# A change to a kernel

A Trainium2 kernel in raw Bass. Each change is traced through the code before it is run; then its result is given, and at the end why.

## The inputs

From the reference program:

~~~python
kernel_name = 'mk_decoder_preln_d1_seqx_r4_b5a06d'
~~~

The reference program's inputs, by name, type and shape:

~~~text
x: float32 [8, 256, 512]
ctx_1024: float32 [8, 256, 256]
fside_BxSx2_0: float32 [8, 256, 2]
L0_attn_wqkv: float32 [1536, 512]
L0_attn_wg: float32 [512, 512]
L0_attn_wo: float32 [512, 512]
L0_attn_gn_weight: float32 [8]
L0_attn_gn_bias: float32 [8]
L0_xattn_Wq: float32 [512, 512]
L0_xattn_Wkv: float32 [256, 1024]
L0_xattn_Wout: float32 [512, 512]
L0_xattn_bout: float32 [512]
L0_ffn_gate_w: float32 [8, 512]
L0_ffn_expert_fc1: float32 [8, 352, 512]
L0_ffn_expert_fc2: float32 [8, 352, 512]
L0_ffn_expert_proj: float32 [8, 512, 352]
L0_ffn_shared_fc1: float32 [1408, 512]
L0_ffn_shared_fc2: float32 [1408, 512]
L0_ffn_shared_proj: float32 [512, 1408]
L0_ffn_shared_gate_w: float32 [1, 512]
~~~

## The kernel

This version passes the check below. Parts that the changes do not touch are left out, as marked.

~~~python
from contextlib import ExitStack
import concourse.bass as bass
import numpy as np
from concourse import mybir
FP32 = mybir.dt.float32
FP32R = mybir.dt.float32r
FP16 = mybir.dt.float16
BF16 = mybir.dt.bfloat16
I32 = mybir.dt.int32
ALU = mybir.AluOpType
ACT = mybir.ActivationFunctionType
AX = mybir.AxisListType
P = 128
B, S, C = 8, 256, 512
NT = B * S // P
TB = S // P
# ... lines 17 to 821 left out
                first_low(0, 1)
                for n in range(2):
                    first_sum(1, n)
                    first_low(1, n)
            for a, value in ((two, 2.0), (power, -0.5)):
                nc.gpsimd.memset(a[:, :], value).then_inc(pads, 1)
            for which in range(2):
                nc.gpsimd.memset(fix[:, which, :], 1.0 - which).then_inc(pads, 1)
            pool.wait_ge(pads, 4)
            pool.sem_inc(zl_done, 1)
            pool.sem_inc(ret_done, 2)
            pool.sem_inc(y_done, 1)
            for t, read, done in ((0, tile_var, tile_rstd), (1, var_done, rstd_done)):
                pool.wait_ge(read, 1)
                nc.gpsimd.tensor_tensor(rstd[:, t:t + 1], var[:, t:t + 1], power[:, :], ALU.pow).then_inc(done, 1)
            for c in range(4):
                rotated(c, 0)
            root(1)
            with pool.Fori(0, B - 2) as b:
                body(b)
            body(B - 2)
            last_body(B - 1)
    return held
def cross_attention(nc, X, Wa, Wb, first, csT, wb_dram, ctx_dram, bout_dram, pack_dram, ident, held, final, lead, ws_dram, gate_dram, const_dram, tri_dram):
    VW = 32
    HP = XH // 2
    with ExitStack() as mem:
        def sb(name, shape, dt=FP32):
            return mem.enter_context(nc.sbuf_tensor("b_" + name, shape, dt))
        def sem(name):
            return nc.alloc_semaphore("b_" + name)
        wh, wl = Wa[:, 0:3, :], Wa[:, 3:6, :]
        qT, kT = (Wb[:, 2 * n:2 * n + 2, :].rearrange("p a (m s) -> p (a m) s", s=S) for n in range(2))
        xh = sb("xh", [P, KT, S], FP32R)
        xn = sb("xn", [P, TB, C])
        ch, cl = sb("ch", [P, CKT, S], FP32R), sb("cl", [P, CKT, S], FP32R)
        xl = sb("xl", [P, KT, S], FP32R)
        craw = sb("craw", [P, CKT, S])
        pf = sb("pf", [P, 8, TB * S])
        vp = sb("vp", [P, TB * XH, VW])
        at = sb("at", [P, 2, S])
        attn = sb("attn", [P, TB, C])
        ah, al = xh, xl
        vn = sb("vn", [P, TB, C])
        ac = sb("ac", [P, 2, 2, S])
        with nc.sbuf_tensor("b_bs", [P, 2, 2, S], FP32) as bs:
            pass
        lo = sb("lo", [P, 2, 2, S], FP32R)
        hi = sb("hi", [P, 2, 2, S], FP32R)
        bout = sb("bout", [P, C])
        st, mv = sb("st", [P, TB, 6]), sb("mv", [P, TB, 2])
        var, rstd, spare, power = sb("var", [P, TB]), sb("rstd", [P, TB]), sb("spare", [P, 1]), sb("power", [P, 1])
        zero = sb("zero", [P, 1])
        fst, fm = sb("fst", [P, TB, 6]), sb("fm", [P, TB, 2])
        fmean, fvar, frstd = final
        mx = sb("mx", [P, TB, XH])
        nm = sb("nm", [P, TB, P])
        mT = sb("mT", [32, 2, S], FP32R)
        rs = sb("rs", [P, TB * 4])
        raw = sb("raw", [P, 2048])
        def pb(name, shape):
            return mem.enter_context(nc.psum_tensor("b_" + name, shape, FP32))
        rt = pb("rt", [P, 4, 512])
        av = pb("av", [P, 512])
        nat = pb("nat", [P, 512])
        gm = pb("gm", [P, 2, 512])
        raw_in, bout_in, ctx_in = sem("raw_in"), sem("bout_in"), first.ctx_in
        presets, dve_own = sem("presets"), sem("dve_own")
        wh_done, wl_done = sem("wh_done"), sem("wl_done")
        hi_out, lo_out = [sem("hi_out0"), sem("hi_out1")], [sem("lo_out0"), sem("lo_out1")]
        ready, chunk_in = sem("ready"), first.chunk_in
        var_done, rstd_done, xn_done = sem("var_done"), sem("rstd_done"), sem("xn_done")
        ch_done, cl_done, fvar_done, frstd_done = sem("ch_done"), sem("cl_done"), sem("fvar_done"), sem("frstd_done")
        gm_mm, gm_read = [sem("gm_mm0"), sem("gm_mm1")], [sem("gm_read0"), sem("gm_read1")]
        xh_done, ah_done = sem("xh_done"), sem("ah_done")
        summed, rh_done, rl_done = sem("summed"), sem("rh_done"), sem("rl_done")
        v_read, bias_added = sem("v_read"), sem("bias_added")
        row_mm, mx_done, nm_done = sem("row_mm"), sem("mx_done"), sem("nm_done")
        mt_mm, mt_done, m_moved = sem("mt_mm"), sem("mt_done"), [sem("m_moved0"), sem("m_moved1")]
        st_mm, e_done, av_done, at_done, nat_done, attn_done = (
# ... lines 902 to 919 stand in the diff
            total, per = 0, 0
            for m, use in enumerate(ORDER):
                if m % 2 == place % 2:
                    more, done = ahead - use[0] // T + (m <= place), int(use[1] in AHEAD)
                    if isinstance(g, int):
                        total += max(min(g + more, B) - done, 0)
                    else:
                        total, per = total + more - done, per + 1
            return total if isinstance(g, int) else g * per + total
        def due(i, live, step):
            return [d for d in live if i - d * T == step]
        def pairs(i, live, lag):
            return [(d, i - d * T - lag) for d in live if 0 <= i - d * T - lag < HP]
        def quads(i, live, lag):
            return [(d, (i - d * T - lag) // 2) for d in live if 0 <= i - d * T - lag < HP and (i - d * T - lag) % 2 == 0]
        def bodies(engine, run):
            run(-1, (1,))
            run(0, (0, 1))
            run(1, (-1, 0, 1))
            with engine.Fori(2, B - 1) as b:
                run(b, (-2, -1, 0, 1))
            run(B - 1, (-2, -1, 0))
            run(B, (-2, -1))
            run(B + 1, (-2,))
        def over(engine):
            for what in ("q", "v"):
                engine.wait_ge(gm_read[BANK[what, 1]], uses(B - 1, what, 1))
        def fresh(g):
            return isinstance(g, int) and g <= 0
        def second(g):
            return isinstance(g, int) and g == 1
        @block.sync
        def _(sp):
            def context(g):
                sp.wait_ge(cl_done, g - 1)
                sp.dma_start(craw[:, :, :], ctx_dram[g, :, :, :]).then_inc(ctx_in, 16)
            def rotated_out(g, n):
                which, c = n // 2, n % 2
                for split, done, out, terms in ((hi, rh_done, hi_out, ((0, 2), (0, 1))[which]), (lo, rl_done, lo_out, ((1,), (2,))[which])):
                    sp.wait_ge(done, g * 4 + (n - 3))
                    sp.sem_inc(ready, 1)
                    for x in terms:
                        sp.dma_start(pack_dram[g, which, x * XD:(x + 1) * XD, :, c, :].rearrange("(r i) h s -> (i h) r s", r=2),
                                     as_f32(split[:, :, c, :])).then_inc(out[c], 16)
            def chunk(g, f):
                c = f // 2
                if f % 2 == 0 and not fresh(g):
                    sp.wait_ge(hi_out[c], g * 64)
                    sp.sem_inc(ready, 1)
                    sp.wait_ge(lo_out[c], g * 32)
                    sp.sem_inc(ready, 1)
                if fresh(g) and f == 3:
                    sp.wait_ge(cl_done, 1)
                if fresh(g) and f == 2:
                    sp.wait_ge(first.last_out, 48)
                    for n in range(2):
                        sp.wait_ge(gm_read[BANK["v", n]], uses(0, "v", n))
                if not fresh(g):
                    sp.wait_ge(st_mm, (g - 1) * HP + (4 * f + 4))
                first.load_chunk(sp, (kT, qT), pack_dram, g, f)
            def maxima(g, k):
                sp.wait_ge(mt_done, g * 4 + (k + 1))
                for c in range(2):
                    for e in range(2):
                        row = 64 * e + 48 + c
                        sp.dma_start(as_f32(qT[row:row + 1, 4 * k:4 * k + 4, :]),
                                     as_f32(mT[8 * c + e:8 * c + e + 7:2, k % 2, :])).then_inc(m_moved[k % 2], 16)
            def lead_loads():
                over(sp)
                sp.dma_start(lead.wraw[0][:, 1, :], ws_dram[0, :, :]).then_inc(lead.raw_in[0], 16)
                sp.dma_start(lead.graw[:, :, :], gate_dram).then_inc(lead.const_in, 16)
                sp.dma_start(lead.const[:, :], const_dram).then_inc(lead.const_in, 16)
                sp.dma_start(lead.tri[:, :], tri_dram).then_inc(lead.const_in, 16)
                sp.dma_start(lead.wraw[1][:, 1, :], ws_dram[1, :, :]).then_inc(lead.raw_in[1], 16)
            def body(b, live):
                for i in range(T):
                    if isinstance(b, int) and b == B - 1 and i == 1:
                        lead_loads()
                    if isinstance(b, int) and b == 0 and i == 3:
                        sp.dma_start(raw[:, :], wb_dram[2, :, :]).then_inc(raw_in, 16)
                    for k in range(4):
                        for d in due(i, live, 4 * k + 5):
                            maxima(b + d, k)
                    for d in due(i, live, -14):
                        if not (isinstance(b, int) and (b + d + 1 >= B or b + d == 0)):
                            context(b + (d + 1))
                    for n, step in enumerate(SUMS):
                        for d in due(i, live, step + 2):
                            if not fresh(b + d):
                                rotated_out(b + d, n)
                    for f in range(4):
                        for d in due(i, live, 4 * f - 4):
                            if f >= 2 or not fresh(b + d):
# ... lines 1013 to 1017 left out
        def _(pe):
# ... lines 1019 to 1037 left out
            def values(g, q):
                if q == 0:
                    pe.wait_ge(v_read, g + 1)
                if not (fresh(g) and q == 0):
# ... lines 1042 to 1060 left out
            def use(g, what, n, parts):
                bank = BANK[what, n]
                out = gm[:, bank, :]
                a = slice(n % 2 * P, (n % 2 + 1) * P)
                if 0 in parts:
                    earlier = uses(g, what, n) - 1
                    if not (isinstance(earlier, int) and earlier == 0):
                        pe.wait_ge(gm_read[bank], earlier)
                if what == "x":
# ... lines 1070 to 1073 left out
                elif what == "k":
# ... lines 1075 to 1081 left out
                elif what == "q":
                    if n == 0 and 0 in parts:
                        for t in range(TB):
                            pe.wait_ge(gm_read[BANK["x", t]], uses(g, "x", t))
# ... lines 1086 to 1091 left out
                elif what == "v":
                    high, low = (first.ch, first.cl) if fresh(g) else (ch, cl)
# ... lines 1094 to 1097 left out
                elif what == "o":
# ... lines 1099 to 1102 left out
                else:
                    if 0 in parts:
                        pe.wait_ge(wl_done, 1)
                        pe.wait_ge(gm_read[BANK["o", n]], uses(g, "o", n))
# ... lines 1107 to 1109 left out
                if PARTS[what] - 1 in parts:
                    last.then_inc(gm_mm[bank], 1)
            def lead_turn(t):
                pe.wait_ge(lead.xn_done, t + 1)
                if t < 2:
                    for n in range(2):
                        pe.wait_ge(gm_read[BANK["w", n]], uses(B - 2, "w", n))
# ... lines 1117 to 1121 left out
            def body(b, live):
                for i in range(T):
                    if isinstance(b, int) and b == 0 and i == 0:
                        for n in range(2):
                            use(0, "v", n, (0, 1))
                    for d, p in pairs(i, live, 0):
                        rows(b + d, p)
                    for d, p in pairs(i, live, LAGS):
                        logits(b + d, p)
                    for d, q in quads(i, live, LAGV + 1):
                        turn_values(b + d, q)
                    for k in range(4):
                        for d in due(i, live, 4 * k + 4):
                            turn_maxima(b + d, k)
                        for d in due(i, live, 4 * k + 5):
                            pe.wait_ge(mt_done, (b + d) * 4 + (k + 1))
                    if isinstance(b, int) and b == B and 4 <= i < 8:
                        lead_turn(i - 4)
                    if isinstance(b, int) and b == B and i == 10:
                        pe.wait_ge(lead.xl_done, 4)
                    for d, q in quads(i, live, LAGV):
                        values(b + d, q)
                    for step, what, n, parts in PLAN:
                        for d in due(i, live, step):
                            if not (fresh(b + d) and step < 0):
                                use(b + d, what, n, parts)
            bodies(pe, body)
        @block.vector
        def _(dve):
            def bn_first(g):
                nc.vector.bn_stats(out=st[:, 0, :], in_=X[:, g * TB, :])
            def statistics(g, own):
                own.step(nc.vector.bn_stats(out=st[:, 1, :], in_=X[:, g * TB + 1, :]))
                nc.vector.tensor_copy(spare[:, :], st[:, 0, 0:1])
                for t in range(TB):
                    last = nc.vector.bn_aggr(out=mv[:, t, :], in_=st[:, t, :])
                own.step(last)
                nc.vector.tensor_scalar(var[:, :], mv[:, :, 1], EPS, None, ALU.add).then_inc(var_done, 1)
            def normalize(g, t):
                if t == 0:
                    dve.wait_ge(rstd_done, g)
                last = nc.vector.tensor_scalar(xn[:, t, :], X[:, g * TB + t, :], mv[:, t, 0:1], rstd[:, t:t + 1], ALU.subtract, ALU.mult)
                if t == TB - 1:
                    last.then_inc(xn_done, 1)
            def take(g, what, n):
                bank = BANK[what, n]
                src = gm[:, bank, :]
                a = slice(n % 2 * P, (n % 2 + 1) * P)
                if what in ("x", "o"):
                    high, low, done, ahead = (xh, xl, xh_done, 1) if what == "x" else (ah, al, ah_done, 0)
                    dve.wait_ge(done, g * 2 + (n + 1 - 2 * ahead))
                    nc.vector.tensor_tensor(low[:, :, a], src.rearrange("p (m s) -> p m s", s=P), as_f32(high[:, :, a]), ALU.subtract)\
                        .then_inc(gm_read[bank], 1)
                elif what in ("k", "q"):
                    dve.wait_ge(gm_mm[bank], uses(g, what, n))
                    if not (second(g) and what == "k"):
                        dve.wait_ge(lo_out[n], g * 32 + (-32 if what == "k" else -16))
                    for k, dst in enumerate((ac, bs)):
                        angle = csT[:, k, bass.ts(g, S)].rearrange("p (o s) -> p o s", o=1).to_broadcast([P, 2, S])
                        last = nc.vector.tensor_tensor(dst[:, :, n, :], src.rearrange("p (r s) -> p r s", s=S), angle, ALU.mult)
                    last.then_inc(gm_read[bank], 1)
                elif what == "w":
                    dve.wait_ge(gm_mm[bank], uses(g, what, n))
                    dve.wait_ge(bias_added, g + 1)
                    tile = X[:, g * TB + n, :]
                    nc.vector.tensor_tensor(tile, src, tile, ALU.add).then_inc(gm_read[bank], 1)
            def maximum(g, p):
                dve.wait_ge(row_mm, g * HP + (p + 1))
                nc.vector.tensor_reduce(out=mx[:, :, 2 * p:2 * p + 2].rearrange("p t e -> p e t"),
                                        in_=rt[:, 0:2, :].rearrange("p e (t s) -> p e t s", s=S), op=ALU.max, axis=AX.X).then_inc(mx_done, 1)
            def negate(g, k, own):
                dve.wait_ge(mx_done, g * HP + (4 * k + 5))
                part = mx[:, :, 8 * k:8 * k + 8]
                if fresh(g) and k == 0:
                    dve.wait_ge(presets, 3)
                else:
                    dve.wait_ge(mt_mm, g * 4 + k)
                own.step(nc.vector.tensor_scalar(nm[:, :, 0:8].bitcast(FP32R), part, -1.0, None, ALU.mult))
                nc.vector.scalar_tensor_tensor(out=nm[:, :, 8:16], in0=part, scalar=-1.0, in1=nm[:, :, 0:8],
                                               op0=ALU.mult, op1=ALU.subtract).then_inc(nm_done, 1)
            def group(g, q, own):
                dve.wait_ge(attn_done, g * 8 + (q + 1))
                dve.wait_ge(nat_done, g * 8 + (q + 1))
                src = nat[:, 0:S].rearrange("p (q d) -> p q d", d=VW)
                own.step(nc.vector.reciprocal(rs[:, :], src[:, :, XD]))
                dst = attn[:, :, 64 * q:64 * q + 64].rearrange("p t (h d) -> p t h d", h=4)
                nc.vector.tensor_tensor(dst, src[:, :, 0:XD].rearrange("p (t h) d -> p t h d", t=TB),
                                        rs[:, :].rearrange("p (t h o) -> p t h o", t=TB, o=1).to_broadcast([P, TB, 4, XD]),
                                        ALU.mult).then_inc(attn_done, 1)
            def final_first(g, own):
                for t in range(TB):
                    dve.wait_ge(gm_read[BANK["w", t]], uses(g, "w", t))
                nc.vector.tensor_copy(spare[:, :], st[:, 0, 0:1])
                own.step(nc.vector.bn_stats(out=fst[:, 0, :], in_=X[:, g * TB, :]))
            def final_statistics(g, own):
                own.step(nc.vector.bn_stats(out=fst[:, 1, :], in_=X[:, g * TB + 1, :]))
                nc.vector.tensor_copy(spare[:, :], fst[:, 0, 0:1])
                for t in range(TB):
                    last = nc.vector.bn_aggr(out=fm[:, t, :], in_=fst[:, t, :])
                own.step(last)
                nc.vector.tensor_copy(fmean[:, bass.ts(g, TB)], fm[:, :, 0])
                nc.vector.tensor_scalar(fvar[:, bass.ts(g, TB)], fm[:, :, 1], EPS, None, ALU.add).then_inc(fvar_done, 1)
            PER = 2 + 4 + 8 + 3
            counted = {"n": 0}
            def body(b, live):
                if isinstance(b, int):
                    own = Chain(dve, dve_own, base=counted["n"])
                else:
                    own = Chain(dve, dve_own, PER, b, counted["n"] - 2 * PER)
                for i in range(T):
                    if isinstance(b, int) and b == 0 and i == 10:
                        low_weights()
                    if isinstance(b, int) and b == B:
                        if i == 0:
# ... lines 1236 to 1243 stand in the diff
                        maximum(b + d, p)
                    for k in range(4):
                        for d in due(i, live, 4 * k + 3):
                            negate(b + d, k, own)
                    for d, q in quads(i, live, LAGV + 1):
                        group(b + d, q, own)
                    for d in due(i, live, -16):
                        if not fresh(b + d):
                            bn_first(b + d)
                    for d in due(i, live, -15):
                        if not fresh(b + d):
                            statistics(b + d, own)
                    for t in range(TB):
                        for d in due(i, live, -14 + t):
                            if not fresh(b + d):
                                normalize(b + d, t)
                    if not (isinstance(b, int) and b > B):
                        for d in due(i, live, 45):
                            final_first(b + d, own)
                        for d in due(i, live, 46):
                            final_statistics(b + d, own)
                if isinstance(b, int):
                    counted["n"] += own.n
                else:
                    assert own.n == PER, own.n
                    counted["n"] += (B - 3) * PER
            def lead_shift():
                over(dve)
                dve.wait_ge(frstd_done, 2)
                nc.vector.scalar_tensor_tensor(out=lead.shift_by[:, 0:4], in0=fmean[:, 0:4], scalar=-1.0, in1=frstd[:, 0:4],
                                               op0=ALU.mult, op1=ALU.mult).then_inc(lead.shift_done, 1)
            def lead_low(t):
                dve.wait_ge(lead.xh_done, t + 1)
                at = slice(t * P, (t + 1) * P)
                nc.vector.tensor_tensor(lead.xl[0][:, :, at], gm[:, t % 2, :].rearrange("p (m s) -> p m s", s=P),
                                        as_f32(lead.xh[0][:, :, at]), ALU.subtract).then_inc(lead.xl_done, 1)
            def low_weights():
                dve.wait_ge(wh_done, 1)
                nc.vector.tensor_tensor(wl[:, 2, :], raw[:, :], as_f32(wh[:, 2, :]), ALU.subtract).then_inc(wl_done, 1)
            dve.sem_inc(mx_done, 1)
            bodies(dve, body)
        @block.scalar
        def _(act):
            def take(g, what, n):
                bank = BANK[what, n]
                src = gm[:, bank, :]
                a = slice(n % 2 * P, (n % 2 + 1) * P)
                if what in ("x", "o", "v"):
                    act.wait_ge(gm_mm[bank], uses(g, what, n))
                if what == "x":
                    if n == 0 and not (isinstance(g, int) and g < 3):
                        for t in range(TB):
                            act.wait_ge(gm_mm[BANK["w", t]], uses(g - 3, "w", t))
                    if n == 0 and second(g):
                        act.wait_ge(first.last_out, 48)
                    nc.scalar.copy(xh[:, :, a], src.rearrange("p (m s) -> p m s", s=P)).then_inc(xh_done, 1)
                elif what == "o":
                    if n == 0 and not (isinstance(g, int) and g + 2 >= B):
                        for c in range(2):
                            act.wait_ge(gm_mm[BANK["q", c]], uses(g + 2, "q", c))
                    nc.scalar.copy(ah[:, :, a], src.rearrange("p (m s) -> p m s", s=P)).then_inc(ah_done, 1)
                elif what == "v":
                    if not fresh(g):
                        act.wait_ge(v_read, g)
                    nc.scalar.copy(vn[:, n, :], src).then_inc(gm_read[bank], 1)
            def high_context(g):
                act.wait_ge(ctx_in, g * 16)
                landed = first.craw if second(g) else craw
                nc.scalar.copy(ch[:, :, :], landed[:, :, :]).then_inc(ch_done, 1)
            def high_rows(g, n):
                act.wait_ge(summed, g * 4 + (n - 3))
                if not (second(g) and n < 2):
                    act.wait_ge(hi_out[n % 2], g * 64 + (-32 if n >= 2 else -64))
                nc.scalar.copy(hi[:, :, n % 2, :], ac[:, :, n % 2, :]).then_inc(rh_done, 1)
            def maxima_out(g, k):
                act.wait_ge(mt_mm, g * 4 + (k + 1))
                if not (fresh(g) and k < 2):
                    act.wait_ge(m_moved[k % 2], g * 128 + k // 2 * 64)
                nc.scalar.copy(mT[:, k % 2, :], av[0:32, S:2 * S]).then_inc(mt_done, 1)
            def values_out(g, q):
                act.wait_ge(av_done, g * 8 + (q + 3))
                nc.scalar.copy(at[:, q % 2, :], av[:, 0:S]).then_inc(at_done, 1)
            def exponentials(g, p):
                act.wait_ge(st_mm, g * HP + (p + 1))
                if p % 2 == 0:
                    act.wait_ge(av_done, g * 8 + (p // 2 + 1))
                s = p % 4 * 2
                nc.scalar.activation(pf[:, s:s + 2, :], rt[:, 2:4, :], ACT.Exp, scale=XD ** -0.5, bias=zero[:, :]).then_inc(e_done, 1)
            def lead_normal(t):
                if t == 0:
                    act.wait_ge(lead.shift_done, 1)
                nc.scalar.activation(lead.xn[0][:, t, :], X[:, t, :], ACT.Identity, scale=frstd[:, t:t + 1],
                                     bias=lead.shift_by[:, t:t + 1]).then_inc(lead.xn_done, 1)
            def lead_high(t):
                act.wait_ge(lead.tx_done, t + 1)
                nc.scalar.copy(lead.xh[0][:, :, t * P:(t + 1) * P], gm[:, t % 2, :].rearrange("p (m s) -> p m s", s=P))\
                    .then_inc(lead.xh_done, 1)
            def body(b, live):
                for i in range(T):
                    if isinstance(b, int) and b == 0:
                        if i == 9:
                            act.wait_ge(raw_in, 16)
                            nc.scalar.copy(wh[:, 2, :], raw[:, :]).then_inc(wh_done, 1)
                        if i == 1:
                            for n in range(2):
                                take(0, "v", n)
                    if isinstance(b, int) and b == B:
                        if 1 <= i < 5:
                            lead_normal(i - 1)
                        if 5 <= i < 9:
                            lead_high(i - 5)
# ... lines 1355 to 1362 stand in the diff
                        if not fresh(b + d):
                            high_context(b + d)
                    for d, p in pairs(i, live, LAGS):
                        exponentials(b + d, p)
                    for n, step in enumerate(SUMS):
                        for d in due(i, live, step + 1):
                            if not fresh(b + d):
                                high_rows(b + d, n)
                    for k in range(4):
                        for d in due(i, live, 4 * k + 4):
                            maxima_out(b + d, k)
                    for d, q in quads(i, live, LAGV):
                        values_out(b + d, q)
            act.wait_ge(presets, 2)
            bodies(act, body)
        @block.gpsimd
        def _(pool):
            def root(g):
                pool.wait_ge(var_done, g)
                nc.gpsimd.tensor_tensor(rstd[:, :], var[:, :], power[:, :].to_broadcast([P, TB]), ALU.pow).then_inc(rstd_done, 1)
            def final_root(g):
                pool.wait_ge(fvar_done, g + 1)
                nc.gpsimd.tensor_tensor(frstd[:, bass.ts(g, TB)], fvar[:, bass.ts(g, TB)], power[:, :].to_broadcast([P, TB]), ALU.pow)\
                    .then_inc(frstd_done, 1)
            def low_context(g):
                pool.wait_ge(ch_done, g)
                landed = first.craw if second(g) else craw
                nc.gpsimd.tensor_tensor(cl[:, :, :], landed[:, :, :], as_f32(ch[:, :, :]), ALU.subtract).then_inc(cl_done, 1)
            def sum_rows(g, n):
                use = ROTATED[n]
                pool.wait_ge(gm_read[BANK[use]], uses(g, *use))
                c = n % 2
                nc.gpsimd.tensor_tensor(ac[:, 0, c, :], ac[:, 0, c, :], bs[:, 1, c, :], ALU.subtract)
                nc.gpsimd.tensor_tensor(ac[:, 1, c, :], bs[:, 0, c, :], ac[:, 1, c, :], ALU.add).then_inc(summed, 1)
            def low_rows(g, n):
                pool.wait_ge(rh_done, g * 4 + (n - 3))
                c = n % 2
                nc.gpsimd.tensor_tensor(lo[:, :, c, :], ac[:, :, c, :], as_f32(hi[:, :, c, :]), ALU.subtract).then_inc(rl_done, 1)
            def copy_values(g):
                for t in range(TB):
                    pool.wait_ge(gm_read[BANK["v", t]], uses(g, "v", t))
                if not fresh(g):
                    pool.wait_ge(av_done, g * 8 + 2)
                nc.gpsimd.tensor_tensor(vp[:, :, 0:XD], vn[:, :, :].rearrange("p t (h d) -> p (t h) d", d=XD),
                                        zero[:, :].rearrange("p (a b) -> p a b", b=1).to_broadcast([P, TB * XH, XD]), ALU.add).then_inc(v_read, 1)
            def add_bias(g):
                if not fresh(g):
                    pool.wait_ge(xn_done, g)
                pool.wait_ge(bout_in, 16)
                for t in range(TB):
                    tile = X[:, g * TB + t, :]
                    last = nc.gpsimd.tensor_tensor(tile, tile, bout[:, :], ALU.add)
                last.then_inc(bias_added, 1)
            def lead_split(k):
                pool.wait_ge(lead.raw_in[k], 16)
                raw_k, w_k = lead.wraw[k], lead.w[k]
                nc.gpsimd.tensor_tensor(w_k[:, 0, :], raw_k[:, 1, :], zero[:, :].to_broadcast([P, 3 * C]), ALU.add).then_inc(lead.high_done, 1)
                pool.wait_ge(lead.high_done, k + 1)
                nc.gpsimd.tensor_tensor(w_k[:, 1, :], raw_k[:, 1, :], as_f32(w_k[:, 0, :]), ALU.subtract).then_inc(lead.w_done, 1)
            def body(b, live):
                for i in range(T):
                    if isinstance(b, int) and b == B and i == 0:
                        pool.wait_ge(nm_done, 4 * B)
                        lead_split(0)
                        pool.wait_ge(lead.gwh_done, 1)
                        nc.gpsimd.tensor_tensor(lead.gwl[:, :, :], lead.graw[:, :, :], as_f32(lead.gwh[:, :, :]), ALU.subtract)\
                            .then_inc(lead.gwl_done, 1)
                        lead_split(1)
                    if isinstance(b, int) and b == 0 and i == 6:
                        pool.wait_ge(first.last_out, 48)
                        nc.gpsimd.memset(vp[:, :, :], 0.0).then_inc(presets, 1)
                        pool.wait_ge(presets, 4)
                        nc.gpsimd.memset(vp[:, :, XD:XD + 1], 1.0).then_inc(presets, 1)
                    for d in due(i, live, -16):
                        if not fresh(b + d):
                            low_context(b + d)
                    for d in due(i, live, -15):
                        if not fresh(b + d):
                            root(b + d)
                    if not (isinstance(b, int) and b > B):
                        for d in due(i, live, 47):
                            final_root(b + d)
                    for n, step in enumerate(SUMS):
                        for d in due(i, live, step + 1):
                            if not fresh(b + d):
                                low_rows(b + d, n)
                        for d in due(i, live, step):
                            if not fresh(b + d):
                                sum_rows(b + d, n)
                    for d in due(i, live, 1):
                        add_bias(b + d)
                    for d in due(i, live, 9):
# ... lines 1455 to 2251 left out
~~~

## The check

Each version is built for the chip and then run in the instruction-level simulator with its race detector on. The run must end, and the outputs must be finite and agree with the reference within bounds. A version can fail by a data race, a semaphore race, a deadlock, NaN or inf, wrong values, a read of memory that it has not written, or a refusal by the build. The simulator fills memory that was never written with NaN and refuses most reads of bytes that still belong to an earlier tile.

## Change 1, to the kernel above

~~~diff
--- before.py
+++ after.py
@@ -902,18 +902,16 @@
             sem(k) for k in ("st_mm", "e_done", "av_done", "at_done", "nat_done", "attn_done"))
         block = mem.enter_context(nc.Block())
         T, LAGS, LAGV = 16, 8, 11
-        PLAN = [(32, "w", 1, (0, 1)), (33, "w", 1, (2,)), (34, "w", 1, (3,)), (-14, "k", 0, (0,)), (-13, "k", 0, (1,)),
-                (-12, "x", 0, (0,)), (-12, "x", 1, (0,)), (-11, "k", 1, (0, 1)),
-                (-10, "q", 0, (0, 1)), (-9, "q", 0, (2,)), (-8, "q", 0, (3,)), (-8, "q", 1, (0,)), (-7, "q", 1, (1,)), (-6, "q", 1, (2, 3)),
-                (27, "o", 0, (0,)), (27, "o", 1, (0,)), (-4, "v", 0, (0, 1)), (-3, "v", 1, (0,)), (-2, "v", 1, (1,)),
-                (30, "w", 0, (0, 1)), (31, "w", 0, (2, 3))]
+        PLAN = [(32, "w", 1, (0, 1, 2, 3)), (-14, "k", 0, (0, 1)), (-14, "k", 1, (0, 1)), (-12, "x", 0, (0,)), (-12, "x", 1, (0,)),
+                (-10, "q", 0, (0, 1, 2, 3)), (-8, "q", 1, (0, 1, 2, 3)), (-6, "v", 0, (0, 1)), (-6, "v", 1, (0, 1)),
+                (28, "o", 0, (0,)), (28, "o", 1, (0,)), (30, "w", 0, (0, 1, 2, 3))]
         PARTS = {"x": 1, "k": 2, "q": 4, "v": 2, "o": 1, "w": 4}
         ORDER = [use[:3] for use in PLAN if 0 in use[3]]
-        ENDS = [use[:3] for use in PLAN if PARTS[use[1]] - 1 in use[3]]
+        TAKES = [(use[0] + (2 if use[1:3] == ("k", 1) else 1),) + use[1:3] for use in PLAN]
         BANK = {use[1:]: n % 2 for n, use in enumerate(ORDER)}
         AHEAD = ("x", "k", "q")
         ROTATED = (("k", 0), ("k", 1), ("q", 0), ("q", 1))
-        SUMS = (-12, -10, -7, -5)
+        SUMS = (-13, -12, -9, -7)
         def uses(g, what, n):
             place = [use[1:] for use in ORDER].index((what, n))
             ahead = ORDER[place][0] // T
@@ -1236,8 +1234,8 @@
                             lead_shift()
                         if 6 <= i < 10:
                             lead_low(i - 6)
-                    for step, what, n in ENDS:
-                        for d in due(i, live, step + 1):
+                    for step, what, n in TAKES:
+                        for d in due(i, live, step):
                             if not (fresh(b + d) and step < 0):
                                 take(b + d, what, n)
                     for d, p in pairs(i, live, 0):
@@ -1355,8 +1353,8 @@
                         if i == 0:
                             act.wait_ge(lead.const_in, 48)
                             nc.scalar.copy(lead.gwh[:, :, :], lead.graw[:, :, :]).then_inc(lead.gwh_done, 1)
-                    for step, what, n in ENDS:
-                        for d in due(i, live, step + 1):
+                    for step, what, n in TAKES:
+                        for d in due(i, live, step):
                             if not (fresh(b + d) and step < 0):
                                 take(b + d, what, n)
                     for d in due(i, live, -16):
~~~

### Trace

1. The diff, hunk by hunk.
- `PLAN`: twelve entries, each holding all parts of one use of a `gm` bank. k0 and k1 both go to -14, x stays at -12, q0 at -10, q1 at -8, v0/v1 move to -6, "o" from 27 to 28, w0 at 30, w1 at 32.
- `ENDS` becomes `TAKES`: readers at step+1, or step+2 for k1.
- `ORDER`, `BANK` and `uses` are derived again from the new list; this touches `gm`, `gm_mm`, `gm_read`.
- `SUMS` becomes (-13, -12, -9, -7): this moves `sum_rows`, `high_rows`, `low_rows`, `rotated_out`.
- The vector and scalar loops iterate `TAKES` with `due(i, live, step)`.

2. Bank order. `ORDER` is w1, k0, k1, x0, x1, q0, q1, v0, v1, o0, o1, w0, so bank 0 serves w1, k1, x1, q1, v1, o1 and bank 1 serves k0, x0, q0, v0, o0, w0. Modulo T = 16 the slots are 0, 2, 2, 4, 4, 6, 8, 10, 10, 12, 12, 14, which is monotone. `uses` counts by body and then by list place, so its count agrees with the PE's issue order.

3. First trips of `uses`. For `uses(0,"v",0)`: place 7, ahead -1. k0, x0 and q0 give 1 - 1 = 0, v0 gives 1, o0 and w0 clip to 0; total 1. For `uses(1,"k",0)`: k0 gives 2 - 1 = 1, x0 and q0 give 0, v0 gives 1; total 2, so the PE waits for 1, which is the scalar copy of v(0). A middle trip uses `g * per + total` with no clipping active: the largest index, from w0 with g = b-1, is b+2 ≤ B. Counts hold, also at the end through `min(g + more, B)`.

4. Can a bank reuse deadlock? Reader slots are k0 3, k1 4, x 5, q0 7, q1 9, v 11, o 13, w0 15, w1 1. x1 on the PE in slot 4 needs the read of k1, which the vector queue issues in slot 4 before `maximum`. Everything ahead of it there is slot 3 work, fed by PE slot 3. All other reuses depend on readers of earlier slots. No cycle appears.

5. Rotation buffers. `bs` and `lo` share bytes (`with nc.sbuf_tensor("b_bs", ...) as bs: pass`). The vector take of q waits `lo_out[n]` for `g * 32 - 16`, and k for `g * 32 - 32`; `low_rows` follows `rh_done`, which follows `summed`. So each half c is free before it is rewritten. k0: take 3, sum 3, high and low 4, out 5; the q0 take is in slot 7, so its wait is met by a DMA issued in slot 5. `high_rows` for q waits `hi_out` at `g * 64 - 32`. Chunk f=0 goes at -4, after the q0 output at -7; f=2 goes at 4, after the q1 output at -5. The chain holds.

6. `ch`/`cl` and `vn`. v now runs at -6 and its scalar take at -5 waits `gm_mm`; `high_context(g+1)` stands later on the same queue at step 0 of g, so `ch` is not overwritten early, and `cl` follows `ch_done`. The take of v waits `v_read` for g. The line after `due(i, live, 9)` that issues `copy_values` is left out, though a slot 9 issue precedes slot 11.

7. `xh`/`ah` alias. x(g) in slot 5 waits for the w matmuls of g-3, whose last is in slot 0 of the same body. o(g) in slot 13 waits for the q matmuls of g+2, in slots 6 and 8. Both fit, and the low halves follow `xh_done` and `ah_done`.

8. "o" moves one slot, so who overwrites its source? It consumes `attn`, a single buffer `[P, TB, C]`. The writer is `group(g, q)`: `dst = attn[:, :, 64 * q:64 * q + 64]`, run for `quads(i, live, LAGV + 1)`, lag 12. Eight groups of 64 columns of four heads make XD = 16, XH = 32, HP = 16. So group(g+1, 0) falls at step 12 of g+1, which is step 28 of g: exactly the new step of o(g). Batch g's own last group is at step 26.

9. What orders that write after the reads by o(g)? `group` waits `attn_done` at `g * 8 + (q + 1)` and `nat_done` at the same count. `group` adds one to `attn_done` per call, eight a batch, so the threshold is one above the number of earlier groups; the extra count comes from a line left out. It is a constant offset, so it carries no per-batch signal from o. `nat_done` comes from `turn_values` on the PE.

10. PE order in slot 12: `rows`, `logits`, then `turn_values(b + d, q)` for q=0, then `turn_maxima`, and last the `PLAN` loop with o0 and o1. Before the change o(g) was issued in slot 11, ahead of `turn_values(g+1, 0)`; the Trainium skill's page on TensorE says matmuls complete in program order, so `nat_done` implied that o had finished reading. Now `nat_done` fires before o starts.

11. Could another wait close it on the vector side? In slot 12 that queue has no take (o's is 13). `maximum` waits `row_mm` and `negate` waits `mx_done` and `mt_mm`, the latter in slots 3, 7, 11 and 15 only. All the `row_mm` counts needed come from before the o matmuls on the PE. The takes that would observe o stand in slot 13, after `group`. The left-out lines of "o" can only gate the PE, which cannot hold back `group`; holding `turn_values` does not help either, since it precedes o.

12. Concrete collision, body 1: PE slot 12 issues `turn_values(1, 0)`, then o0(0) and o1(0) over `attn`. The vector engine, released by `nat_done` = 9, does a small reciprocal and writes `attn[:, :, 0:64]` for both token blocks of batch 1. Both touch columns 0..63 with no order between them. This repeats for every batch except the last.

13. Weighing. Banks, counts and rotation survive. The `attn` overwrite against the transposes of "o" lacks any ordering on every schedule, so the race detector should meet it in body 1. Wrong values would be a consequence, met later. Forecast: a data race on `attn`.

Verdict before the run: it fails with a data race (chance of passing: 5 in 100).

### Result

The version failed with a data race.

~~~text
RaceCondition: Single-core race (core 0)
WRITE(b_attn) without proper synchronization with prior op READ(b_attn) which is PE instruction #2221, but this WRITE is only synchronized with PE instructions through #2218.
Prior Instruction I-3414 :  PE Matmult wait:S[b_attn_done]>=9 out=[dt.float32@b_gm_set+512:[[1024, 128], [1, 128]]] in=[dt.float32@identity_set:[[128, 128], [1, 128]], dt.float32@b_attn_set:[[1024, 128], [1, 128]]] start_tensor_calc=True stop_tensor_calc=True is_transpose=True tile_size=(128, 128) tile_position=(0, 0) 
Current Instruction I-4812 : DVE TensorTensor wait:S[b_dve_own]>=20 out=[dt.float32@b_attn_set:[[1024, 128], [512, 2], [1, 64]]] in=[dt.float32@b_nat_set:[[512, 128], [32, 8], [1, 16]], dt.float32@b_rs_set:[[8, 128], [1, 8], [0, 16]]] op=AluOpType.mult  update:S[b_attn_done]++1
~~~

## Trying a fix

Steps 8 to 12 found this. The PE transpose #2221, waiting `b_attn_done` >= 9, is "o" of batch 0. DVE I-4812 is `group`'s multiply, ordered only through PE #2218. The slot 28 in `PLAN` is at fault; step 27 puts "o" before `turn_values(g + 1, 0)`, so `nat_done` covers the read.

~~~diff
--- before.py
+++ after.py
@@ -905,5 +905,5 @@
         PLAN = [(32, "w", 1, (0, 1, 2, 3)), (-14, "k", 0, (0, 1)), (-14, "k", 1, (0, 1)), (-12, "x", 0, (0,)), (-12, "x", 1, (0,)),
                 (-10, "q", 0, (0, 1, 2, 3)), (-8, "q", 1, (0, 1, 2, 3)), (-6, "v", 0, (0, 1)), (-6, "v", 1, (0, 1)),
-                (28, "o", 0, (0,)), (28, "o", 1, (0,)), (30, "w", 0, (0, 1, 2, 3))]
+                (27, "o", 0, (0,)), (27, "o", 1, (0,)), (30, "w", 0, (0, 1, 2, 3))]
         PARTS = {"x": 1, "k": 2, "q": 4, "v": 2, "o": 1, "w": 4}
         ORDER = [use[:3] for use in PLAN if 0 in use[3]]
~~~

`nat_done` now follows both "o" transposes in PE order. Steps 27 and 28 lie in the same body and list place, so `BANK` and `uses` keep their values. The new tightness is slot 11: o0 and o1 need the scalar reads of v0 and v1, which stand early in slot 11 and depend on PE slot 10. The last batch still follows `lead.xl_done` at slot 10. A fault that the first one hid remains the main risk. Chance of passing: 84 in 100.

The patched version passed the check.

The run confirms that step 27 for "o" closes the race and that no second fault hid behind it in this check; the patched version was not run on a chip. The patch cures the fault and gives up only the one-step move of "o"; the rest of change 1 stays. That `nat_done` covers the read rests on the left-out body of `turn_values`. The printed lines give a second order: `TAKES` puts the vector takes of "o" back in slot 12, ahead of `group`. Vector waits on `gm_mm` of both banks for the previous batch's "o", before `group`'s first multiply of a batch, would be another place.

## Why change 1 failed

A single buffer may be rewritten only when the write is ordered after all of its earlier readers; between two engines that order rests on a wait, direct or through other engines. Matmuls complete in program order by the TensorE skill page, so a count that a PE matmul raises covers the matmuls that the PE issued earlier, and not those it issues later.

Before the change the printed lines held a second order as well: the vector takes of "o", which wait `ah_done`, stood in slot 12 ahead of `group`. Change 1 moved them to slot 13, behind `group`, so it removed both orders.

On a chip. The message decides the failure. A chip could be harmed too: the skill's overview says engines run in parallel, and unsynced access to the same memory is a real hazard. Not run.

The trace in hindsight. The forecast was right, by the real cause. Steps 8, 10 and 12 decided it, and they hold. The message confirms columns 0..63, and its `attn_done` 9 is batch 0's eight groups plus the extra count of step 9.

Left-out lines carry the source of `nat_done` and the extra `attn_done` count in step 9, the place of `copy_values` in step 6, and the body of "o" in step 8, whose read of `attn` the message confirms. The patched version keeps `TAKES`, `SUMS` and all of the new `PLAN` but the step of "o". Its pass settles for the check the doubts of steps 2 to 7, with "o" at step 27 instead of 28.

To carry over. When a reader moves later in a software-pipelined schedule, find the next batch's writer of its single buffer and check whether the semaphore that releases that writer is still raised after the moved reader on the reader's queue, or whether another wait ahead of the writer still covers that reader.
